# A change to a kernel

A Trainium2 kernel in raw Bass. Each change is traced through the code before it is run; then its result is given, and at the end why.

## The inputs

From the reference program:

~~~python
kernel_name = 'mk_gnn_preln_d4_gnn_r32_4b845e'
~~~

The reference program's inputs, by name, type and shape:

~~~text
x: float32 [50000, 128]
src: int32 [50000]
dst: int32 [50000]
edge_attr_10: float32 [50000, 10]
L0_gnn_W_ee: float32 [10, 128]
L0_gnn_b_ee: float32 [128]
L0_gnn_W_pre: float32 [384, 128]
L0_gnn_b_pre: float32 [128]
L0_gnn_W_post: float32 [1664, 128]
L0_gnn_b_post: float32 [128]
L0_gnn_W_lin: float32 [128, 128]
L0_gnn_b_lin: float32 [128]
L1_gnn_W_msg_1: float32 [128, 128]
L1_gnn_b_msg_1: float32 [128]
L1_gnn_W_msg_2: float32 [128, 128]
L1_gnn_b_msg_2: float32 [128]
L1_gnn_W_msg_3: float32 [128, 128]
L1_gnn_b_msg_3: float32 [128]
L1_gnn_W_att_1: float32 [256, 1]
L1_gnn_b_att_1: float32 [1]
L1_gnn_W_att_2: float32 [256, 1]
L1_gnn_b_att_2: float32 [1]
L1_gnn_W_att_3: float32 [256, 1]
L1_gnn_b_att_3: float32 [1]
L1_gnn_W_c1: float32 [256, 128]
L1_gnn_b_c1: float32 [128]
L1_gnn_W_c2: float32 [128, 128]
L1_gnn_b_c2: float32 [128]
L2_gnn_W: float32 [128, 128]
L2_gnn_b: float32 [128]
~~~

## The kernel

This version passes the check below. Parts that the changes do not touch are left out, as marked.

~~~python
from contextlib import ExitStack
import concourse.bass as bass
from concourse import mybir
F32 = mybir.dt.float32
BF16 = mybir.dt.bfloat16
I32 = mybir.dt.int32
U8 = mybir.dt.uint8
ALU = mybir.AluOpType
ACT = mybir.ActivationFunctionType
AX_X = mybir.AxisListType.X
P = 128
D = 128
# ... lines 13 to 15 left out
TPG = 4
# ... lines 17 to 19 left out
NPAD = GROUPS * ROWS
# ... lines 21 to 28 left out
(S_INV, S_HAS, S_LOG, S_ALOG, S_GCN, S_DINV, S_THIRD) = range(NSC)
assert LAST_P * TPG + (GROUPS - 1) * ROWS == N and GROUPS % 2 == 0
def pipeline(eng, *stages):
    stages = [s if isinstance(s, tuple) else (n, s) for n, s in enumerate(stages) if s is not None]
    depth = max(delay for delay, _ in stages)
    head = 2 + depth + (depth % 2)
    def peeled(steps):
        for t in steps:
            for s, stage in stages:
                if 0 <= t - s < GROUPS:
                    stage(t - s, (t - s) % 2, (t - s) // 2)
    peeled(range(head))
    with eng.Fori(head // 2, GROUPS // 2 - 1) as j:
        for v in range(2):
            for s, stage in stages:
                back, slot = (v - s) // 2, (v - s) % 2
                stage(j * 2 + (2 * back + slot), slot, j + back)
    peeled(range(GROUPS - 2, GROUPS + depth))
def at_start(g):
    return isinstance(g, int) and g < 2
def ready(eng, sem, g, per=1):
    eng.wait_ge(sem, (g + 1) * per)
def freed(eng, sem, g, per=1):
    if not at_start(g):
        eng.wait_ge(sem, (g - 1) * per)
def passed(eng, sem, g, per=1):
    if not (isinstance(g, int) and g == 0):
        eng.wait_ge(sem, g * per)
def landed(eng, sems, u, r, inc=16):
    eng.wait_ge(sems[u], (r + 1) * inc)
def drained(eng, sems, u, r, inc=16):
    if not (isinstance(r, int) and r == 0):
        eng.wait_ge(sems[u], r * inc)
def rows_of(table, g, cols=None):
    t = table[0:NPAD, :].rearrange("(g p k) d -> g p k d", p=P, k=TPG)
    return t[g] if isinstance(g, int) else t[bass.ds(g, 1)].rearrange("o p k d -> (o p) k d")
# ... lines 65 to 73 left out
class Chain:
    def __init__(self, eng, sem):
        self.eng, self.sem, self.n = eng, sem, 0
    def __call__(self, ins):
        self.n += 1
        ins.then_inc(self.sem, 1)
        self.eng.wait_ge(self.sem, self.n)
class Scope:
# ... lines 82 to 88 left out
    def sb(self, name, shape, dt=F32):
        return self.ctx.enter_context(self.nc.sbuf_tensor(f"{self.name}_{name}", shape, dt))
    def ps(self, name, shape, dt=F32):
        return self.ctx.enter_context(self.nc.psum_tensor(f"{self.name}_{name}", shape, dt))
    def sem(self, name):
        self.sems.append(self.nc.alloc_semaphore(f"{self.name}_{name}"))
        return self.sems[-1]
    def pair(self, name):
        return [self.sem(f"{name}{u}") for u in range(2)]
def build(nc, a, out):
    ctx = ExitStack()
    with ctx:
        R = Scope(nc, ctx, "r")
        dram = lambda name, shape, dt=F32: nc.dram_tensor(name, shape, dt).ap()
# ... lines 103 to 110 left out
        x2_tab = dram("x2_tab", (NPAD, D))
# ... lines 112 to 139 left out
        c_pre, c_post, c_m3, c_c2, c_gcn = (R.sb(n, [P, D]) for n in ("c_pre", "c_post", "c_m3", "c_c2", "c_gcn"))
        c_m1, c_m2, c_c1 = (R.sb(n, [P, 1]) for n in ("c_m1", "c_m2", "c_c1"))
        c_att = R.sb("c_att", [P, 4])
        with ExitStack() as c2:
# ... lines 144 to 146 left out
            before = S.sb("before", [P, P])
# ... lines 148 to 170 left out
            filled, loaded, built, chain, gchain = (S.sem(n) for n in ("filled", "loaded", "built", "chain", "gchain"))
# ... lines 172 to 243 left out
            turned, taken, mul, kept = (S.sem(n) for n in ("turned", "taken", "mul", "kept"))
# ... lines 245 to 312 left out
            hot, used, counted, scanned, logs = (S.sem(n) for n in ("hot", "used", "counted", "scanned", "logs"))
            with nc.Block() as block:
# ... lines 315 to 361 left out
                def _(act):
                    act.wait_ge(counted, 15)
                    act.activation(nsc[:, :, S_GCN, :], tmp[2][:, :, :], ACT.Sqrt).then_inc(logs, 1)
                    act.activation(nsc[:, :, S_DINV, :], tmp[1][:, :, :], ACT.Sqrt).then_inc(logs, 1)
# ... lines 366 to 386 left out
            hopped = S.sem("hopped")
# ... lines 388 to 395 left out
        class Norm:
            def __init__(self, S, src, dst):
# ... lines 398 to 403 left out
                self.sums, self.moments, self.root, self.inverse, self.scaled, self.done, self.held = (
                    S.sem(n) for n in ("ln_sums", "ln_moments", "ln_root", "ln_inverse", "ln_scaled", "ln_done",
                                        "ln_held"))
            def moments_of(self, v, g, u):
# ... lines 408 to 412 left out
                v.sem_inc(self.held, 1)
                for k in range(TPG):
                    ins = v.bn_aggr(self.mv[:, u, k, :], self.stats[:, u, k, :])
                ins.then_inc(self.moments, 1)
            def root_of(self, act, g, u):
                ready(act, self.moments, g)
                freed(act, self.inverse, g)
                act.activation(self.std[:, u, :], self.mv[:, u, :, 1], ACT.Sqrt, bias=eps[:, :]).then_inc(self.root, 1)
            def scale_of(self, v, g, u):
                ready(v, self.root, g)
                freed(v, self.done, g)
                v.reciprocal(self.scale[:, u, :], self.std[:, u, :]).then_inc(self.inverse, 1)
                ready(v, self.inverse, g)
                v.scalar_tensor_tensor(out=self.shift[:, u, :], in0=self.mv[:, u, :, 0], scalar=-1.0,
                                       in1=self.scale[:, u, :], op0=ALU.mult, op1=ALU.mult).then_inc(self.scaled, 1)
            def relu_of(self, act, g, u):
                ready(act, self.scaled, g)
                for k in range(TPG):
                    ins = act.activation(self.dst(u)[:, k, :], self.src(u)[:, k, :], ACT.Relu,
                                         scale=self.scale[:, u, k:k + 1], bias=self.shift[:, u, k:k + 1])
                ins.then_inc(self.done, 1)
        def flat(ap):
            return ap.rearrange("p k d -> p (k d)")
        def turn(pe, dst, src, done):
            for k in range(TPG):
                ins = pe.transpose(dst[:, k * P:(k + 1) * P], src[:, k, :], ident[:, :])
            ins.then_inc(done, 1)
# ... lines 440 to 442 left out
        def node_gather(pool, table, dst, index, stage, staged, got, sent, u, g):
            cols = index[:, g * TPG:(g + 1) * TPG] if isinstance(g, int) else index[:, bass.ds(g * TPG, TPG)]
            pool.tensor_copy(stage[:, u, :], cols).then_inc(staged, 1)
            ready(pool, staged, g)
            pool.sem_inc(sent, 1)
# ... lines 448 to 451 left out
        with ExitStack() as c2:
# ... lines 453 to 459 left out
            x_in, h_out, b_out = S.pair("x_in"), S.pair("h_out"), S.pair("b_out")
            turned, ht_there, prod, b_there = (S.sem(n) for n in ("turned", "ht_there", "prod", "b_there"))
            ln = Norm(S, lambda u: x[:, u], lambda u: h[:, u])
            with nc.Block() as block:
                @block.sync
                def _(sp):
                    def load(g, u, r):
                        freed(sp, ln.done, g)
                        if is_last(g):
                            sp.dma_start(x[0:LAST_P, u, :, :], tail_rows(a["x"])).then_inc(x_in[u], 16)
                        else:
                            t = a["x"][0:(GROUPS - 1) * ROWS, :].rearrange("(g p k) d -> g p k d", p=P, k=TPG)
                            t = t[g] if isinstance(g, int) else t[bass.ds(g, 1)].rearrange("o p k d -> (o p) k d")
                            sp.dma_start(x[:, u, :, :], t).then_inc(x_in[u], 16)
# ... lines 474 to 477 left out
                def _(v):
                    def moments(g, u, r):
                        landed(v, x_in, u, r)
                        ln.moments_of(v, g, u)
                    def scales(g, u, r):
                        ln.scale_of(v, g, u)
                    def take_turned(g, u, r):
# ... lines 485 to 491 stand in the diff
                        ln.root_of(act, g, u)
                    def relu(g, u, r):
                        drained(act, h_out, u, r)
                        freed(act, turned, g)
                        ln.relu_of(act, g, u)
                    def take_b(g, u, r):
                        ready(act, prod, g)
                        drained(act, b_out, u, r)
                        act.copy(flat(b[:, u]), pb[u][:, :]).then_inc(b_there, 1)
                    def store_h(g, u, r):
                        ready(act, ln.done, g)
                        act.dma_start(rows_of(h0_tab, g), h[:, u, :, :]).then_inc(h_out[u], 16)
# ... lines 504 to 510 stand in the diff
                        ready(pe, ln.done, g)
                        freed(pe, ht_there, g)
# ... lines 513 to 521 left out
        with ExitStack() as c2:
# ... lines 523 to 535 left out
            staged, sent, ea_turned, ea_there, msg, squared, bounds, held = (
                S.sem(n) for n in ("staged", "sent", "ea_turned", "ea_there", "msg", "squared", "bounds", "held"))
            scanned = [S.sem(f"scanned{q}") for q in range(4)]
            back = [S.sem(f"back{q}") for q in range(4)]
            taken = [S.sem(f"taken{q}") for q in range(4)]
            EA_FULL = E // P - (GROUPS - 1) * TPG
            EA_REST = E - (E // P) * P
            with nc.Block() as block:
                @block.gpsimd
                def _(pool):
                    def gather(g, u, r):
                        drained(pool, got, u, r, 16 * TPG)
                        pool.sem_inc(sent, 1)
                        freed(pool, msg, g)
                        pool.sem_inc(sent, 1)
# ... lines 551 to 569 left out
                def _(pe):
                    def turn_ea(g, u, r):
# ... lines 572 to 576 left out
                        pe.sem_inc(held, 1)
                        pe.transpose(pe_t[0:TPG * ED, :], ea[:, u].rearrange("p k d -> p (k d)"), ident[:, :])\
                            .then_inc(ea_turned, 1)
                    def messages(g, u, r):
# ... lines 581 to 589 left out
                    def turn_back(g, u, r):
                        for q in range(4):
                            pe.wait_ge(scanned[q], g + 2)
                            passed(pe, taken[q], g)
                            for k in range(TPG):
# ... lines 595 to 601 stand in the diff
                        v.memset(run[q][:, 1, ROWS - 1:ROWS], 0.0).then_inc(scanned[q], 1)
                    def scans(g, u, r):
                        m = keep[:, g * ROWS:(g + 1) * ROWS] if isinstance(g, int) else keep[:, bass.ds(g * ROWS, ROWS)]
                        ready(v, squared, g)
                        for q, (gate, data, op0, op1) in enumerate((
                                (m, pt[u][:, :], ALU.mult, ALU.add), (m, sq[:, u, :], ALU.mult, ALU.add),
                                (low[:, u, :], pt[u][:, :], ALU.add, ALU.max),
                                (high[:, u, :], pt[u][:, :], ALU.add, ALU.min))):
# ... lines 610 to 617 left out
                def _(act):
                    def take_ea(g, u, r):
# ... lines 620 to 622 left out
                    def gates(g, u, r):
# ... lines 624 to 627 left out
                        act.activation(high[:, u, :], m, ACT.Copy, scale=-BIG, bias=BIG).then_inc(bounds, 1)
                        ready(act, msg, g)
                        act.activation(sq[:, u, :], pt[u][:, :], ACT.Square).then_inc(squared, 1)
                    def take_back(g, u, r):
                        for q in range(4):
                            ready(act, back[q], g)
                            if q == 0:
                                drained(act, res_out, u, r)
                            act.copy(res[:, u, :, q, :], pr[q][:, :].rearrange("p (k d) -> p k d", k=TPG))\
                                .then_inc(taken[q], 1)
                    def store(g, u, r):
# ... lines 639 to 645 stand in the diff
        def scalar_of(g, which, k):
            if isinstance(g, int):
                return nsc[:, g, which, k:k + 1]
            return nsc[:, bass.ds(g, 1), which, k]
        def row_bc(ap):
            return ap.unsqueeze(1).to_broadcast([P, TPG, D])
        def gather_steps(pool, table, rows, index, stage, staged, got, sent, used):
            def gather(g, u, r):
                drained(pool, got, u, r, 16 * TPG)
                pool.sem_inc(sent, 1)
                used(pool, g)
                pool.sem_inc(sent, 1)
                node_gather(pool, table, rows[:, u], index, stage, staged, got, sent, u, g)
            return gather
        with ExitStack() as c2:
# ... lines 661 to 674 left out
            got, x_in, h_in, x_out, h_out = (S.pair(n) for n in ("got", "x_in", "h_in", "x_out", "h_out"))
            (staged, sent, turned, h0t_there, a_prod, a_biased, a_masked, means, sqs, squares, var_there, shifted, std_there, xc_there,
             q_turned, q_taken, prod, mix1, mix2, x1_there) = (S.sem(n) for n in (
                 "staged", "sent", "turned", "h0t_there", "a_prod", "a_biased", "a_masked", "means", "sqs", "squares",
                 "var_there", "shifted", "std_there", "xc_there", "q_turned", "q_taken", "prod", "mix1", "mix2", "x1_there"))
            relud, hop_staged, hop_taken = S.sem("relud"), S.sem("hop_staged"), S.sem("hop_taken")
# ... lines 681 to 683 left out
            ln = Norm(S, lambda u: x1[:, u], lambda u: h1[:, u])
            with nc.Block() as block:
                @block.gpsimd
                def _(pool):
                    gather = gather_steps(pool, e0_tab, agg, last_i, stage, staged, got, sent,
                                          lambda p, g: freed(p, q_turned, g, 4))
                    def add_bias(g, u, r):
                        landed(pool, x_in, u, r)
                        pool.sem_inc(sent, 1)
                        freed(pool, mix1, g)
                        pool.sem_inc(sent, 1)
                        pool.tensor_tensor(xc[:, u], x[:, u], row_bc(c_post[:, :]), ALU.add).then_inc(xc_there, 1)
# ... lines 696 to 699 left out
                def _(sp):
                    def load(g, u, r):
                        freed(sp, xc_there, g)
                        if is_last(g):
                            sp.dma_start(x[0:LAST_P, u, :, :], tail_rows(a["x"])).then_inc(x_in[u], 16)
                        else:
                            t = a["x"][0:(GROUPS - 1) * ROWS, :].rearrange("(g p k) d -> g p k d", p=P, k=TPG)
                            t = t[g] if isinstance(g, int) else t[bass.ds(g, 1)].rearrange("o p k d -> (o p) k d")
                            sp.dma_start(x[:, u, :, :], t).then_inc(x_in[u], 16)
                        freed(sp, turned, g)
                        sp.dma_start(h0[:, u, :, :], rows_of(h0_tab, g)).then_inc(h_in[u], 16)
# ... lines 711 to 755 left out
                def _(v):
                    def aggregates(g, u, r):
# ... lines 758 to 760 left out
                        v.tensor_tensor(am[:, :, :], pa[:, :].rearrange("p (k d) -> p k d", k=TPG), row_bc(c_pre[:, :]),
                                        ALU.add).then_inc(a_biased, 1)
                        landed(v, got, u, r, 16 * TPG)
                        v.tensor_tensor(mean[:, :, :], A[:, :, 0:D], scalars(g, S_INV), ALU.mult).then_inc(means, 1)
                        v.tensor_tensor(sq[:, :, :], A[:, :, D:2 * D], scalars(g, S_INV), ALU.mult).then_inc(sqs, 1)
                        ready(v, a_biased, g)
                        v.tensor_tensor(am[:, :, :], am[:, :, :], scalars(g, S_HAS), ALU.mult).then_inc(a_masked, 1)
                        ready(v, means, g)
                        freed(v, std_there, g)
                        v.tensor_tensor(var[:, u], mean[:, :, :], mean[:, :, :], ALU.mult).then_inc(squares, 1)
# ... lines 771 to 774 left out
                        v.tensor_tensor(A[:, :, 0:D], mean[:, :, :], am[:, :, :], ALU.add).then_inc(shifted, 1)
                        ready(v, squares, g)
                        v.tensor_tensor(var[:, u], sq[:, :, :], var[:, u], ALU.subtract).then_inc(var_there, 1)
                    def mix(g, u, r):
                        ready(v, prod, g)
                        ready(v, xc_there, g)
                        drained(v, x_out, u, r)
# ... lines 782 to 799 left out
                    def scales(g, u, r):
# ... lines 801 to 808 left out
                def _(act):
# ... lines 810 to 826 left out
                    def norm(g, u, r):
                        ln.root_of(act, g, u)
                        drained(act, h_out, u, r)
                        ln.relu_of(act, g, u)
                    def store(g, u, r):
                        ready(act, x1_there, g)
                        act.dma_start(rows_of(x1_tab, g), x1[:, u, :, :]).then_inc(x_out[u], 16)
                        ready(act, ln.done, g)
                        act.dma_start(rows_of(h1_tab, g), h1[:, u, :, :]).then_inc(h_out[u], 16)
                    pipeline(act, (1, take_agg), (0, take_h0t), (2, norm), (2, store), (0, std))
        with ExitStack() as c2:
# ... lines 838 to 847 left out
            turned, h1t_there, prod1, m1_there, prod2, m2_there, prod3, raw_there, d_there, msg_there, cleared = (
                S.sem(n) for n in ("turned", "h1t_there", "prod1", "m1_there", "prod2", "m2_there", "prod3",
                                   "raw_there", "d_there", "msg_there", "cleared"))
            with nc.Block() as block:
                @block.sync
                def _(sp):
                    def load(g, u, r):
                        freed(sp, turned, g)
                        sp.dma_start(h1[:, u, :, :], rows_of(h1_tab, g)).then_inc(h_in[u], 16)
# ... lines 857 to 860 left out
                def _(pe):
                    def turn_h(g, u, r):
# ... lines 863 to 865 left out
                    def first(g, u, r):
# ... lines 867 to 869 left out
                    def second(g, u, r):
# ... lines 871 to 873 left out
                    def third(g, u, r):
# ... lines 875 to 877 left out
                        for k in range(TPG):
                            rows = slice(k * P, (k + 1) * P)
                            pe.matmul(p4[u][:, k, :], h1t[:, u, rows], w_att[:, :], start=True, stop=True)
# ... lines 881 to 887 stand in the diff
                        ready(act, turned, g)
                        freed(act, prod3, g)
                        act.copy(h1t[:, u, :], pt[:, :]).then_inc(h1t_there, 1)
                    def relu1(g, u, r):
# ... lines 892 to 894 left out
                    def relu2(g, u, r):
# ... lines 896 to 898 left out
                    def relu3(g, u, r):
                        ready(act, raw_there, g)
                        drained(act, m_out, u, r)
                        act.activation(msg[:, u, :, 0:D], raw[:, u], ACT.Relu).then_inc(msg_there, 1)
                    def store(g, u, r):
                        ready(act, msg_there, g)
# ... lines 905 to 911 stand in the diff
                    v.memset(dlog[:, :, :, 3:4], 0.0).then_inc(cleared, 1)
                    def take(g, u, r):
                        ready(v, prod3, g)
                        freed(v, msg_there, g)
                        drained(v, m_out, u, r)
                        v.tensor_tensor(raw[:, u], p3[u][:, :].rearrange("p (k d) -> p k d", k=TPG),
                                        row_bc(c_m3[:, :]), ALU.add)
                        v.tensor_copy(msg[:, u, :, D:D + 3], p4[u][:, :, 0:3]).then_inc(raw_there, 1)
                        drained(v, d_out, u, r)
                        v.tensor_tensor(dlog[:, u, :, 0:3], p4[u][:, :, 3:6],
                                        c_att[:, 0:3].unsqueeze(1).to_broadcast([P, TPG, 3]), ALU.add).then_inc(d_there, 1)
                    pipeline(v, (2, take))
        with ExitStack() as c2:
# ... lines 925 to 939 left out
            (staged, dstaged, sent, logits, logits2, weights, scaled_there, cleared, held) = (
                S.sem(n) for n in ("staged", "dstaged", "sent", "logits", "logits2", "weights", "scaled_there", "cleared", "held"))
            turned = [S.sem(f"turned{j}") for j in range(4)]
            scanned = [S.sem(f"scanned{j}") for j in range(4)]
            back = [S.sem(f"back{j}") for j in range(4)]
            taken = [S.sem(f"taken{j}") for j in range(4)]
            with nc.Block() as block:
# ... lines 947 to 956 left out
                def _(v):
# ... lines 958 to 961 left out
                    def logits_of(g, u, r):
# ... lines 963 to 969 left out
                    def scale_rows(g, u, r):
# ... lines 971 to 973 left out
                        for k in range(TPG):
                            ins = v.tensor_tensor(scaled[:, u, k], rows[:, u, k, 0:D].unsqueeze(1).to_broadcast([P, 3, D]),
                                                  bc(weight[:, u, k, :], D), ALU.mult)
                        ins.then_inc(scaled_there, 1)
                    def scans(g, u, r):
                        m = keep[:, g * ROWS:(g + 1) * ROWS] if isinstance(g, int) else keep[:, bass.ds(g * ROWS, ROWS)]
                        for j in range(4):
                            ready(v, turned[j], g)
                            v.wait_ge(scanned[j], g + 1)
                            freed(v, back[j], g)
                            t, p = (run[j], pt[j]) if j < 3 else (runw, pw)
# ... lines 985 to 991 stand in the diff
                        ready(act, logits2, g)
                        freed(act, scaled_there, g)
                        freed(act, turned[3], g)
                        act.activation(weight[:, u], logit[:, u], ACT.Exp).then_inc(weights, 1)
                    def take_back(g, u, r):
                        for j in range(4):
                            ready(act, back[j], g)
                            if j == 0:
                                drained(act, res_out, u, r)
# ... lines 1001 to 1004 left out
                                act.copy(res[:, u, :, 3 * D:3 * D + 3], prw[:, :, 0:3]).then_inc(taken[3], 1)
                    def store(g, u, r):
# ... lines 1007 to 1013 stand in the diff
                        ready(pe, scaled_there, g)
                        for j in range(3):
# ... lines 1016 to 1018 left out
                        pe.sem_inc(held, 1)
# ... lines 1020 to 1022 left out
                    def turn_back(g, u, r):
# ... lines 1024 to 1030 left out
                        pe.wait_ge(scanned[3], g + 2)
                        passed(pe, taken[3], g)
                        pe.sem_inc(held, 1)
# ... lines 1034 to 1040 stand in the diff
        with ExitStack() as c2:
            S = Scope(nc, c2, "n2")
            x1, h1 = S.sb("x1", [P, 2, TPG, D]), S.sb("h1", [P, 2, TPG, D])
# ... lines 1044 to 1046 left out
            wsum = S.sb("wsum", [P, TPG, 3])
            winv = S.sb("winv", [P, TPG, 3])
# ... lines 1049 to 1064 stand in the diff
                def _(pool):
                    gather = gather_steps(pool, e1_tab, sums, last_i, stage, staged, got, sent,
                                          lambda p, g: freed(p, hn_there, g))
                    def add_bias(g, u, r):
                        landed(pool, x_in, u, r)
                        pool.sem_inc(sent, 1)
# ... lines 1071 to 1077 stand in the diff
                        freed(sp, x1c_there, g)
                        sp.dma_start(x1[:, u, :, :], rows_of(x1_tab, g)).then_inc(x_in[u], 16)
                        freed(sp, h_turned, g)
                        sp.dma_start(h1[:, u, :, :], rows_of(h1_tab, g)).then_inc(h_in[u], 16)
                    pipeline(sp, load)
                    end_of(sp, x_out)
                    end_of(sp, t_out)
                @block.vector
                def _(v):
                    def neighbours(g, u, r):
# ... lines 1088 to 1092 left out
                        third = nsc[:, g, S_THIRD, :] if isinstance(g, int) else nsc[:, bass.ds(g, 1), S_THIRD, :]\
                            .rearrange("p o k -> p (o k)")
                        v.tensor_tensor(wnode[:, :, :], winv[:, :, :], bc(third, 3), ALU.mult).then_inc(w_there, 1)
                        ready(v, w_there, g)
                        freed(v, n_turned, g)
                        for k in range(TPG):
                            ins = v.tensor_scalar(hn[:, u, k, :], sums[:, u, k, 0:D], wnode[:, k, 0:1], None, ALU.mult)
                        ins.then_inc(hn1, 1)
                        for j, (before_, after_) in ((1, (hn1, hn2)), (2, (hn2, hn_there))):
                            ready(v, before_, g)
                            for k in range(TPG):
                                ins = v.scalar_tensor_tensor(out=hn[:, u, k, :], in0=sums[:, u, k, j * D:(j + 1) * D],
                                                             scalar=wnode[:, k, j:j + 1], in1=hn[:, u, k, :],
                                                             op0=ALU.mult, op1=ALU.add)
                            ins.then_inc(after_, 1)
# ... lines 1108 to 1114 stand in the diff
                        ln.moments_of(v, g, u)
                    def scales(g, u, r):
                        ln.scale_of(v, g, u)
                    def gcn_rows(g, u, r):
                        ready(v, g_prod, g)
# ... lines 1120 to 1126 stand in the diff
                        ready(act, h_turned, g)
                        freed(act, u_prod, g)
# ... lines 1129 to 1131 left out
                    def relu_u(g, u, r):
                        ready(act, u_prod, g)
                        freed(act, o_prod, g)
                        act.activation(ut[:, u, :], pu[:, :], ACT.Relu, bias=c_c1[:, :]).then_inc(u_there, 1)
                    def norm(g, u, r):
                        ln.root_of(act, g, u)
                        freed(act, h2_turned, g)
                        ln.relu_of(act, g, u)
                    def take_h2(g, u, r):
                        ready(act, h2_turned, g)
# ... lines 1142 to 1153 stand in the diff
                        landed(pe, h_in, u, r)
                        passed(pe, h1t_there, g)
# ... lines 1156 to 1159 left out
                    def hidden(g, u, r):
                        ready(pe, hnt_there, g)
                        passed(pe, u_there, g)
                        pe.matmul(pu[:, :], w_c1a[:, :], h1t[:, u, :], start=True, stop=False)
                        pe.matmul(pu[:, :], w_c1b[:, :], hnt[:, u, :], start=False, stop=True).then_inc(u_prod, 1)
                    def output(g, u, r):
# ... lines 1166 to 1170 left out
                        ins.then_inc(o_prod, 1)
                    def turn_h2(g, u, r):
                        ready(pe, ln.done, g)
                        passed(pe, h2t_there, g)
                        turn(pe, pt2, h2[:, u], h2_turned)
                    def gcn(g, u, r):
                        ready(pe, h2t_there, g)
                        freed(pe, t2_there, g)
                        for k in range(TPG):
# ... lines 1180 to 1186 stand in the diff
                rows = S.sb("rows", [P, 2, TPG, D])
                scaled = S.sb("scaled", [P, 2, TPG, D])
# ... lines 1189 to 1194 left out
                staged, sent, weighted, turned, scanned, back, res_there, tot_there = (S.sem(n) for n in (
                    "staged", "sent", "weighted", "turned", "scanned", "back", "res_there", "tot_there"))
                with nc.Block() as block:
# ... lines 1198 to 1202 left out
                    def _(pe):
                        def turn_in(g, u, r):
                            if weights is not None:
                                ready(pe, weighted, g)
                            else:
                                landed(pe, got, u, r, 16 * TPG)
                            if not at_start(g):
                                pe.wait_ge(scanned, g)
                            turn(pe, pt[u], (rows if weights is None else scaled)[:, u], turned)
                        def turn_back(g, u, r):
                            pe.wait_ge(scanned, g + 2)
                            freed(pe, res_there if out_tab is not None else tot_there, g)
                            if out_tab is not None and sum_in is not None:
                                freed(pe, tot_there, g)
# ... lines 1217 to 1223 stand in the diff
                        def scan(g, u, r):
                            m = keep[:, g * ROWS:(g + 1) * ROWS] if isinstance(g, int) else keep[:, bass.ds(g * ROWS, ROWS)]
# ... lines 1226 to 1228 left out
                            v.tensor_tensor_scan(run[:, u, :], m, pt[u][:, :], run[:, 1 - u, ROWS - 1:ROWS],
                                                 ALU.mult, ALU.add).then_inc(scanned, 1)
                        def total(g, u, r):
                            landed(v, more_in, u, r)
                            drained(v, tot_out, u, r)
                            if out_tab is not None:
                                ready(v, res_there, g)
                                v.tensor_tensor(tot[:, u], res[:, u], more[:, u], ALU.add).then_inc(tot_there, 1)
# ... lines 1237 to 1243 stand in the diff
                            def weigh(g, u, r):
                                landed(act, got, u, r, 16 * TPG)
                                freed(act, turned, g)
                                for k in range(TPG):
                                    c = slice(g * TPG + k, g * TPG + k + 1) if isinstance(g, int) else bass.ds(g * TPG + k, 1)
                                    ins = act.activation(scaled[:, u, k, :], rows[:, u, k, :], ACT.Copy, scale=weights[:, c])
                                ins.then_inc(weighted, 1)
                            def take(g, u, r):
                                ready(act, back, g)
                                drained(act, res_out, u, r)
                                if sum_in is not None:
                                    freed(act, tot_there, g)
                                act.copy(flat(res[:, u]), pr[u][:, :]).then_inc(res_there, 1)
                            def store(g, u, r):
                                ready(act, res_there, g)
                                act.dma_start(edge_rows_of(out_tab, g), res[:, u, :, :]).then_inc(res_out[u], 16)
# ... lines 1260 to 1268 stand in the diff
                            freed(sp, tot_there, g)
                            sp.dma_start(more[:, u, :, :], edge_rows_of(sum_in, g)).then_inc(more_in[u], 16)
                        if sum_in is not None:
                            pipeline(sp, load)
                        if out_tab is not None:
                            end_of(sp, res_out)
                        if sum_in is not None:
                            end_of(sp, tot_out)
# ... lines 1277 to 1288 stand in the diff
                def _(pool):
                    gather = gather_steps(pool, e2_tab, e2, last_i, stage, staged, got, sent,
                                          lambda p, g: freed(p, sum1, g))
                    pipeline(pool, gather)
# ... lines 1293 to 1299 stand in the diff
                    pipeline(sp, load)
                    end_of(sp, z_out)
                    end_of(sp, y_out)
# ... lines 1303 to 1345 stand in the diff
        with ExitStack() as c2:
            S = Scope(nc, c2, "n4")
# ... lines 1348 to 1350 left out
            staged, sent, scaled, res_there = (S.sem(n) for n in ("staged", "sent", "scaled", "res_there"))
            with nc.Block() as block:
                @block.gpsimd
                def _(pool):
                    pipeline(pool, gather_steps(pool, a3_tab, e3, last_i, stage, staged, got, sent,
                                                lambda p, g: freed(p, scaled, g)))
                @block.vector
                def _(v):
                    def update(g, u, r):
                        landed(v, got, u, r, 16 * TPG)
                        v.tensor_tensor(s3[:, u], e3[:, u], scalars(g, S_DINV), ALU.mult).then_inc(scaled, 1)
                        ready(v, scaled, g)
                        landed(v, y_in, u, r)
                        drained(v, res_out, u, r)
                        v.scalar_tensor_tensor(out=res[:, u], in0=s3[:, u], scalar=0.25, in1=y[:, u],
                                               op0=ALU.mult, op1=ALU.add).then_inc(res_there, 1)
                    pipeline(v, update)
                @block.sync
                def _(sp):
                    def load(g, u, r):
                        freed(sp, res_there, g)
                        sp.dma_start(y[:, u, :, :], rows_of(y_tab, g)).then_inc(y_in[u], 16)
# ... lines 1373 to 1375 left out
                def _(act):
                    def store(g, u, r):
# ... lines 1378 to 1400 left out
~~~

## The check

Each version is built for the chip and then run in the instruction-level simulator with its race detector on. The run must end, and the outputs must be finite and agree with the reference within bounds. A version can fail by a data race, a semaphore race, a deadlock, NaN or inf, wrong values, a read of memory that it has not written, or a refusal by the build. The simulator fills memory that was never written with NaN and refuses most reads of bytes that still belong to an earlier tile.

## Change 1, to the kernel above

~~~diff
--- before.py
+++ after.py
@@ -485,7 +485,7 @@
                         ready(v, turned, g)
                         freed(v, prod, g)
                         v.tensor_copy(ht[:, u, :], pt[u][:, :]).then_inc(ht_there, 1)
-                    pipeline(v, (1, scales), (0, moments), (2, take_turned))
+                    pipeline(v, (1, scales), (2, take_turned), (0, moments))
                 @block.scalar
                 def _(act):
                     def root(g, u, r):
@@ -504,7 +504,7 @@
                     def store_b(g, u, r):
                         ready(act, b_there, g)
                         act.dma_start(rows_of(b0_tab, g), b[:, u, :, :]).then_inc(b_out[u], 16)
-                    pipeline(act, (1, relu), (0, root), (1, store_h), (2, take_b), (2, store_b))
+                    pipeline(act, (1, relu), (1, store_h), (3, take_b), (3, store_b), (0, root))
                 @block.tensor
                 def _(pe):
                     def turn_h(g, u, r):
@@ -595,7 +595,7 @@
                                 ins = pe.transpose(pr[q][:, k * P:(k + 1) * P], run[q][:, u, k * P:(k + 1) * P],
                                                    ident[:, :])
                             ins.then_inc(back[q], 1)
-                    pipeline(pe, turn_ea, messages, turn_back)
+                    pipeline(pe, (2, turn_back), (1, messages), (0, turn_ea))
                 @block.vector
                 def _(v):
                     for q in range(4):
@@ -639,7 +639,7 @@
                         ready(act, taken[3], g)
                         act.dma_start(edge_rows_of(e0_tab, g), res[:, u, :, :, :].rearrange("p k q d -> p k (q d)"))\
                             .then_inc(res_out[u], 16)
-                    pipeline(act, (0, take_ea), (1, gates), (2, take_back), (2, store))
+                    pipeline(act, (2, take_back), (2, store), (1, gates), (0, take_ea))
         def scalars(g, which):
             s = nsc[:, g, which, :] if isinstance(g, int) else nsc[:, bass.ds(g, 1), which, :].rearrange("p o k -> p (o k)")
             return bc(s, D)
@@ -881,7 +881,7 @@
                             ins = pe.matmul(p3[u][:, k * D:(k + 1) * D], m2t[:, u, rows], w_m3[:, :],
                                             start=True, stop=True)
                         ins.then_inc(prod3, 1)
-                    pipeline(pe, (0, turn_h), (2, third), (1, second), (0, first))
+                    pipeline(pe, (3, third), (2, second), (1, first), (0, turn_h))
                 @block.scalar
                 def _(act):
                     def take_h(g, u, r):
@@ -905,7 +905,7 @@
                         act.dma_start(rows_of(m1_tab, g), msg[:, u, :, :]).then_inc(m_out[u], 16)
                         ready(act, d_there, g)
                         act.dma_start(rows_of(d1_tab, g), dlog[:, u, :, :]).then_inc(d_out[u], 16)
-                    pipeline(act, (0, take_h), (1, relu2), (0, relu1), (2, relu3), (2, store))
+                    pipeline(act, (3, relu3), (3, store), (2, relu2), (1, relu1), (0, take_h))
                 @block.vector
                 def _(v):
                     v.memset(msg[:, :, :, D + 3:D + 4], 0.0)
@@ -985,7 +985,7 @@
                             n = P if j < 3 else 3
                             v.tensor_tensor_scan(t[:, u, :], m[0:n], p[:, :], t[:, 1 - u, ROWS - 1:ROWS],
                                                  ALU.mult, ALU.add).then_inc(scanned[j], 1)
-                    pipeline(v, logits_of, scale_rows, scans)
+                    pipeline(v, (1, scale_rows), (2, scans), (0, logits_of))
                 @block.scalar
                 def _(act):
                     def exps(g, u, r):
@@ -1007,7 +1007,7 @@
                         ready(act, taken[3], g)
                         act.dma_start(edge_rows_of(e1_tab, g), res[:, u, :, :]).then_inc(res_out[u], 16)
                     act.wait_ge(cleared, 1)
-                    pipeline(act, (0, exps), (2, take_back), (2, store))
+                    pipeline(act, (2, take_back), (2, store), (0, exps))
                 @block.tensor
                 def _(pe):
                     def turn_in(g, u, r):
@@ -1034,7 +1034,7 @@
                         for k in range(TPG):
                             ins = pe.transpose(prw[:, k, 0:3], runw[0:3, u, k * P:(k + 1) * P], ident[0:3, 0:3])
                         ins.then_inc(back[3], 1)
-                    pipeline(pe, turn_in, turn_back)
+                    pipeline(pe, (1, turn_back), (0, turn_in))
                 @block.sync
                 def _(sp):
                     end_of(sp, res_out)
@@ -1049,16 +1049,17 @@
             wnode = S.sb("wnode", [P, TPG, 3])
             hn = S.sb("hn", [P, 2, TPG, D])
             h1t, hnt, ut, h2t = (S.sb(n, [P, 2, ROWS]) for n in ("h1t", "hnt", "ut", "h2t"))
-            x2, h2, t2 = (S.sb(n, [P, 2, TPG, D]) for n in ("x2", "h2", "t2"))
+            x2, h2, t2, x2s = (S.sb(n, [P, 2, TPG, D]) for n in ("x2", "h2", "t2", "x2s"))
             pt, pn, pu, pt2 = (S.ps(n, [P, ROWS]) for n in ("pt", "pn", "pu", "pt2"))
             po = [S.ps(f"po{u}", [P, ROWS]) for u in range(2)]
             pg = [S.ps(f"pg{u}", [P, ROWS]) for u in range(2)]
             got, x_in, h_in, x_out, t_out = (S.pair(n) for n in ("got", "x_in", "h_in", "x_out", "t_out"))
             (staged, sent, w_floor, w_inv, w_there, hn1, hn2, hn_there, h_turned, n_turned, h1t_there, hnt_there, u_prod,
-             u_there, o_prod, x1c_there, x2_there, h2_turned, h2t_there, g_prod, t2_there) = (S.sem(n) for n in (
+             u_there, o_prod, x1c_there, x2_there, h2_turned, h2t_there, g_prod, t2_there,
+             x2s_there) = (S.sem(n) for n in (
                  "staged", "sent", "w_floor", "w_inv", "w_there", "hn1", "hn2", "hn_there", "h_turned", "n_turned",
                  "h1t_there", "hnt_there", "u_prod", "u_there", "o_prod", "x1c_there", "x2_there", "h2_turned",
-                 "h2t_there", "g_prod", "t2_there"))
+                 "h2t_there", "g_prod", "t2_there", "x2s_there"))
             ln = Norm(S, lambda u: x2[:, u], lambda u: h2[:, u])
             with nc.Block() as block:
                 @block.gpsimd
@@ -1071,7 +1072,13 @@
                         freed(pool, x2_there, g)
                         pool.sem_inc(sent, 1)
                         pool.tensor_tensor(x1c[:, u], x1[:, u], row_bc(c_c2[:, :]), ALU.add).then_inc(x1c_there, 1)
-                    pipeline(pool, gather, add_bias)
+                    def add_next_bias(g, u, r):
+                        ready(pool, x2_there, g)
+                        pool.sem_inc(sent, 1)
+                        drained(pool, x_out, u, r)
+                        pool.sem_inc(sent, 1)
+                        pool.tensor_tensor(x2s[:, u], x2[:, u], row_bc(c_gcn[:, :]), ALU.add).then_inc(x2s_there, 1)
+                    pipeline(pool, (3, add_next_bias), (1, add_bias), (0, gather))
                 @block.sync
                 def _(sp):
                     def load(g, u, r):
@@ -1108,7 +1115,7 @@
                     def update(g, u, r):
                         ready(v, o_prod, g)
                         ready(v, x1c_there, g)
-                        drained(v, x_out, u, r)
+                        freed(v, x2s_there, g)
                         freed(v, ln.done, g)
                         v.tensor_tensor(flat(x2[:, u]), flat(x1c[:, u]), po[u][:, :], ALU.add).then_inc(x2_there, 1)
                         ready(v, x2_there, g)
@@ -1120,7 +1127,7 @@
                         drained(v, t_out, u, r)
                         v.tensor_tensor(t2[:, u], pg[u][:, :].rearrange("p (k d) -> p k d", k=TPG), scalars(g, S_GCN),
                                         ALU.mult).then_inc(t2_there, 1)
-                    pipeline(v, (2, scales), (0, neighbours), (3, gcn_rows), (1, update))
+                    pipeline(v, (3, scales), (4, gcn_rows), (2, update), (0, neighbours))
                 @block.scalar
                 def _(act):
                     def take_in(g, u, r):
@@ -1142,12 +1149,12 @@
                         freed(act, g_prod, g)
                         act.copy(h2t[:, u, :], pt2[:, :]).then_inc(h2t_there, 1)
                     def store(g, u, r):
-                        ready(act, x2_there, g)
-                        act.dma_start(rows_of(x2_tab, g), x2[:, u, :, :]).then_inc(x_out[u], 16)
+                        ready(act, x2s_there, g)
+                        act.dma_start(rows_of(x2_tab, g), x2s[:, u, :, :]).then_inc(x_out[u], 16)
                     def store_t(g, u, r):
                         ready(act, t2_there, g)
                         act.dma_start(rows_of(t2_tab, g), t2[:, u, :, :]).then_inc(t_out[u], 16)
-                    pipeline(act, (2, norm), (2, store), (0, take_in), (2, take_h2), (3, store_t), (0, relu_u))
+                    pipeline(act, (4, take_h2), (4, store_t), (3, norm), (4, store), (1, relu_u), (0, take_in))
                 @block.tensor
                 def _(pe):
                     def turn_in(g, u, r):
@@ -1180,7 +1187,7 @@
                             ins = pe.matmul(pg[u][:, k * D:(k + 1) * D], h2t[:, u, k * P:(k + 1) * P], w_gcn[:, :],
                                             start=True, stop=True)
                         ins.then_inc(g_prod, 1)
-                    pipeline(pe, (1, output), (2, turn_h2), (0, turn_in), (2, gcn), (0, hidden))
+                    pipeline(pe, (4, gcn), (3, turn_h2), (2, output), (1, hidden), (0, turn_in))
         def edge_sums(name, table, index, weights, out_tab, sum_in=None, sum_out=None):
             with ExitStack() as c2:
                 S = Scope(nc, c2, name)
@@ -1217,7 +1224,7 @@
                             for k in range(TPG):
                                 ins = pe.transpose(pr[u][:, k * P:(k + 1) * P], run[:, u, k * P:(k + 1) * P], ident[:, :])
                             ins.then_inc(back, 1)
-                        pipeline(pe, turn_in, turn_back)
+                        pipeline(pe, (1, turn_back), (0, turn_in))
                     @block.vector
                     def _(v):
                         v.memset(run[:, 1, ROWS - 1:ROWS], 0.0).then_inc(scanned, 1)
@@ -1237,7 +1244,7 @@
                             else:
                                 ready(v, back, g)
                                 v.tensor_tensor(flat(tot[:, u]), pr[u][:, :], flat(more[:, u]), ALU.add).then_inc(tot_there, 1)
-                        pipeline(v, *([(0, scan)] + [(2, total)] * (sum_in is not None)))
+                        pipeline(v, *([(2, total)] * (sum_in is not None) + [(0, scan)]))
                     if True:
                         @block.scalar
                         def _(act):
@@ -1260,9 +1267,9 @@
                             def store_tot(g, u, r):
                                 ready(act, tot_there, g)
                                 act.dma_start(edge_rows_of(sum_out, g), tot[:, u, :, :]).then_inc(tot_out[u], 16)
-                            pipeline(act, *([(0, weigh)] * (weights is not None)
+                            pipeline(act, *([(3, store_tot)] * (sum_in is not None)
                                             + [(1, take), (1, store)] * (out_tab is not None)
-                                            + [(3, store_tot)] * (sum_in is not None)))
+                                            + [(0, weigh)] * (weights is not None)))
                     @block.sync
                     def _(sp):
                         def load(g, u, r):
@@ -1277,12 +1284,12 @@
         edge_sums("e2", t2_tab, src_i, None, e2_tab)
         with ExitStack() as c2:
             S = Scope(nc, c2, "n3")
-            e2, x2, t2, x2c, s2, x3, h3, z0, y = (S.sb(n, [P, 2, TPG, D]) for n in (
-                "e2", "x2", "t2", "x2c", "s2", "x3", "h3", "z0", "y"))
+            e2, x2, t2, s2, x3, h3, z0, y = (S.sb(n, [P, 2, TPG, D]) for n in (
+                "e2", "x2", "t2", "s2", "x3", "h3", "z0", "y"))
             stage = S.sb("stage", [P, 2, TPG], I32)
             got, x_in, t_in, z_out, y_out = (S.pair(n) for n in ("got", "x_in", "t_in", "z_out", "y_out"))
-            staged, sent, x2c_there, sum1, sum2, x3_there, z0_there, y_there = (S.sem(n) for n in (
-                "staged", "sent", "x2c_there", "sum1", "sum2", "x3_there", "z0_there", "y_there"))
+            staged, sent, sum1, sum2, x3_there, z0_there, y_there = (S.sem(n) for n in (
+                "staged", "sent", "sum1", "sum2", "x3_there", "z0_there", "y_there"))
             ln = Norm(S, lambda u: x3[:, u], lambda u: h3[:, u])
             with nc.Block() as block:
                 @block.gpsimd
@@ -1293,7 +1300,7 @@
                 @block.sync
                 def _(sp):
                     def load(g, u, r):
-                        freed(sp, x2c_there, g)
+                        freed(sp, x3_there, g)
                         sp.dma_start(x2[:, u, :, :], rows_of(x2_tab, g)).then_inc(x_in[u], 16)
                         freed(sp, sum1, g)
                         sp.dma_start(t2[:, u, :, :], rows_of(t2_tab, g)).then_inc(t_in[u], 16)
@@ -1303,43 +1310,43 @@
                 @block.vector
                 def _(v):
                     def update(g, u, r):
-                        landed(v, x_in, u, r)
-                        freed(v, x3_there, g)
-                        v.tensor_tensor(x2c[:, u], x2[:, u], row_bc(c_gcn[:, :]), ALU.add).then_inc(x2c_there, 1)
                         landed(v, got, u, r, 16 * TPG)
                         landed(v, t_in, u, r)
                         v.tensor_tensor(s2[:, u], e2[:, u], t2[:, u], ALU.add).then_inc(sum1, 1)
                         ready(v, sum1, g)
                         v.tensor_tensor(s2[:, u], s2[:, u], scalars(g, S_GCN), ALU.mult).then_inc(sum2, 1)
                         ready(v, sum2, g)
-                        ready(v, x2c_there, g)
+                        landed(v, x_in, u, r)
                         freed(v, ln.done, g)
                         freed(v, y_there, g)
-                        v.tensor_tensor(x3[:, u], s2[:, u], x2c[:, u], ALU.add).then_inc(x3_there, 1)
+                        v.tensor_tensor(x3[:, u], s2[:, u], x2[:, u], ALU.add).then_inc(x3_there, 1)
                         ready(v, x3_there, g)
                         ln.moments_of(v, g, u)
                     def scales(g, u, r):
                         ln.scale_of(v, g, u)
                     def outputs(g, u, r):
                         ready(v, ln.done, g)
-                        drained(v, z_out, u, r)
-                        v.tensor_tensor(z0[:, u], h3[:, u], scalars(g, S_DINV), ALU.mult).then_inc(z0_there, 1)
                         drained(v, y_out, u, r)
                         v.scalar_tensor_tensor(out=y[:, u], in0=h3[:, u], scalar=0.25, in1=x3[:, u],
                                                op0=ALU.mult, op1=ALU.add).then_inc(y_there, 1)
-                    pipeline(v, (1, scales), (0, update), (1, outputs))
+                    pipeline(v, (1, scales), (1, outputs), (0, update))
                 @block.scalar
                 def _(act):
                     def norm(g, u, r):
                         ln.root_of(act, g, u)
                         freed(act, y_there, g)
                         ln.relu_of(act, g, u)
+                        ready(act, ln.done, g)
+                        drained(act, z_out, u, r)
+                        for k in range(TPG):
+                            ins = act.activation(z0[:, u, k, :], h3[:, u, k, :], ACT.Copy, scale=scalar_of(g, S_DINV, k))
+                        ins.then_inc(z0_there, 1)
                     def store(g, u, r):
                         ready(act, z0_there, g)
                         act.dma_start(rows_of(z0_tab, g), z0[:, u, :, :]).then_inc(z_out[u], 16)
                         ready(act, y_there, g)
                         act.dma_start(rows_of(y_tab, g), y[:, u, :, :]).then_inc(y_out[u], 16)
-                    pipeline(act, (0, norm), (2, store))
+                    pipeline(act, (2, store), (0, norm))
         edge_sums("g1", z0_tab, src_i, None, r1_tab)
         edge_sums("g2", r1_tab, hop_i, hop_w, r2_tab, sum_in=r1_tab, sum_out=a2_tab)
         edge_sums("g3", r2_tab, hop_i, hop_w, None, sum_in=a2_tab, sum_out=a3_tab)
~~~

### Trace

1. The hunks in diff order.
 - First node block: V becomes `(1, scales), (2, take_turned), (0, moments)`; ACT moves `take_b` and `store_b` to delay 3 and `root` to last. No buffers change.
 - First edge block: the PE and ACT lists are reversed with the same delays (`pt`, `pr`, `res`).
 - Message block: PE becomes delays 3, 2, 1, 0 and ACT becomes `relu3`/`store` 3, `relu2` 2, `relu1` 1, `take_h` 0. V `take` stays at 2.
 - Attention edge block: V, ACT and PE lists are reordered.
 - n2: new SBUF `x2s` and semaphore `x2s_there`; Pool gains `add_next_bias`; `update` swaps its `x_out` wait for `x2s_there`; `store` sends `x2s`; the V, ACT and PE lists get new orders and delays.
 - `edge_sums`: the PE, V and ACT lists are reversed.
 - n3: `x2c` and its semaphore are removed; `load` is freed by `x3_there`; `z0` moves from V to ACT; V and ACT lists are reordered.

2. Scheduler rules. `pipeline` keeps the order in which tuples are listed: `for s, stage in stages: if 0 <= t - s < GROUPS: stage(t - s, ...)`. At step t a stage of delay s runs group t-s, and within a step the listed order is the issue order. Each engine has its own instruction stream, so a `wait_ge` holds everything behind it on that engine. For depth 4, `head` = 6, so steps 0 to 5 are peeled with integer g. The loop starts at t = 6, where g is at least 2, so `freed` always waiting there matches the peeled part.

3. First node block. Does V `scales(t-1)` meet its root? ACT issues `root(t-1)` last in its step t-1, behind `relu(t-2)` and `take_b(t-4)`. `relu(t-2)` needs `ln_scaled` of t-2, issued by V first in step t-1. `take_b(t-4)` needs `prod` of t-4, which rests on `take_turned(t-4)` at V step t-2. All of these precede V step t. PE's own list there is left out; no cycle shows in the printed lines.

4. First edge block. PE `turn_back(t-2)` waits `scanned[q]` at g+2, where the memset gives the first increment, so scan t-2 is needed. That rests on `messages(t-2)`, issued at PE step t-1, and ACT `gates(t-2)` at ACT step t-1. Before that gate, ACT step t-1 holds `take_back(t-3)`, which needs `turn_back(t-3)`, the first stage of PE step t-1. The chain runs backward in groups and closes.

5. Message block. ACT `relu3(t-3)` needs `raw_there`, from V `take(t-3)`, which needs `prod3` from PE `third(t-3)`. That needs `relu2(t-3)`, issued at ACT step t-1. ACT `take_h` waits `freed(act, prod3, g)`, which is third of t-2; PE issues this at step t+1, so is that a cycle? At ACT step t, `take_h(t)` waits for `third(t-2)`. PE step t+1 begins with it, and PE step t ends with `turn_h(t)`, needing only load and earlier takes as far as printed. `third(t-2)` needs `relu2(t-2)`, issued at ACT step t ahead of `take_h(t)`; PE's `first(t-1)` and `second(t-2)` before it need `take_h(t-1)` and `relu1(t-2)`, both earlier on ACT. It closes on printed lines.

6. n2 data. Who writes `x2s`? Pool, after `ready(pool, x2_there, g)` and `drained(pool, x_out, u, r)`. The store reads it after `ready(act, x2s_there, g)`. `x2` is overwritten by `update` only after `freed(v, x2s_there, g)` and `freed(v, ln.done, g)`, which cover both the Pool reader and the relu. All Pool operands are in SBUF, which the Trainium skill's GPSIMD page allows. The bytes are covered.

7. n2 Pool order. At step t Pool runs `add_next_bias(t-3)`, `add_bias(t-1)`, `gather(t)`. The first needs `update(t-3)`, whose `x1c_there` came from Pool step t-2 and whose gather is older. `add_bias(t-1)` needs `x2_there` of t-3, already met. This stream does not block itself.

8. n2 V against ACT. V lists `(3, scales), (4, gcn_rows), (2, update), (0, neighbours)`. ACT lists `(4, take_h2), (4, store_t), (3, norm), (4, store), (1, relu_u), (0, take_in)`. The question is whether V's `scales` and ACT's `norm` can meet when `store_t` stands between.
 - V step 3: `scales(0)` waits `ready(v, self.root, 0)`. ACT step 3 has no delay-4 stage yet, so it starts with `norm(0)`: root 0, then relu 0. This completes, and `ln_done` reaches 4's first trip's value of 1.
 - V step 4 begins with `scales(1)`, which waits `ln_root` >= 2.
 - ACT step 4 begins with `take_h2(0)`. It needs `h2_turned` 1 from PE `turn_h2(0)` at PE step 3, which needs `ln.done` 1; this passes.
 - ACT then issues `store_t(0)`: `ready(act, t2_there, g)`, that is `t2_there` >= 1.
 - `t2_there` is raised only by `gcn_rows`: `ALU.mult).then_inc(t2_there, 1)`. V issues `gcn_rows(0)` at step 4, behind `scales(1)`.
 - `ln_root` is raised only in `root_of`, called by `norm`. ACT issues `norm(1)` at step 4, behind `store_t(0)`.

9. Correction of a count in step 8: after `norm(0)`, `ln_done` is simply 1, since only the last of the four activations increments it. The cycle is unaffected: V waits for `ln_root` = 2 while ACT, its issuer, waits for `t2_there` = 1, whose issuer is V behind that wait. PE `gcn(0)` at step 4 can finish and raise `g_prod`, but in step 4 that releases only `gcn_rows(0)`, which V has not reached. At step 4, g is an integer and both `ready` calls are unconditional, so no start-up exemption applies.

10. Whether the earlier order escaped this: there ACT listed `norm` before `store_t`, so root of t-2 was issued ahead of the `t2_there` wait. The new list puts `store_t` first, and V keeps `scales` ahead of `gcn_rows`.

11. Remaining places. In `edge_sums`, ACT `store_tot(t-3)` first needs V `total(t-3)`, issued at V step t-1 ahead of its scan; it needs takes already issued where `out_tab` is given, and `back` from PE `turn_back(t-3)`, at step t-2, where `out_tab` is None. `x2` is freed by `x3_there`, its only reader's increment; `z0` is read on ACT after `z0_there`, and `h3` is held by ACT's wait for `z0_there` in `store(t-2)`, ahead of `norm(t)`, and by `y_there`. V step t `scales(t-1)` needs `norm(t-1)` root, behind `store(t-3)`, which needs `outputs(t-3)` at V step t-2. These close.

12. Weighing. The n2 cycle arises in the peeled head on every schedule, from semaphores with single producers. No data fault was found ahead of it in the printed lines. The forecast is that V and ACT stop in n2 at step 4 and never proceed.

Verdict before the run: it deadlocks (chance of passing: 3 in 100).

### Result

The version deadlocked.

~~~text
DeadlockException: Deadlock detected!
simulate(): machine quiescent with 8 timeline(s) still parked — deadlock:
  Core 0: DVE waits for ACT, ACT waits for DVE.
  The program has branches, so an instruction said to be still to come may never run.
  Core 0: DVE is stuck at I-5783 (Reciprocal, kernel.py:424): n2_ln_root (Sem134) is 1 and must be >= 2. ACT I-6222 (Activation, kernel.py:420) would add 1, but comes 1 instruction after I-6220, where ACT is stuck; 8 more instructions would add to it.
  Core 0: ACT is stuck at I-6220 (DMACopy, kernel.py:1156): n2_t2_there (Sem130) is 0 and must be >= 1. DVE I-5787 (TensorTensor, kernel.py:1128) would add 1, but comes 2 instructions after I-5783, where DVE is stuck; 9 more instructions would add to it.
  Core 0: PE is stuck at I-6526 (EventSemaphore, just before kernel.py:438): n2_ln_done (Sem137) is 1 and must be >= 2. ACT I-6227 (Activation, kernel.py:431) would add 1, but comes 5 instructions after I-6220, where ACT is stuck; 8 more instructions would add to it.
  Core 0: SP is stuck at I-10000 (FusedRegOps, just before kernel.py:1086): n2_x1c_there (Sem125) is 4 and must be >= 5. PL I-5414 (TensorTensor, kernel.py:1074) would add 1, but comes 5 instructions after I-5406, where PL is stuck; 5 more instructions would add to it.
  Core 0: PL is stuck at I-5406 (EventSemaphore, just before kernel.py:1080): n2_x2_there (Sem126) is 2 and must be >= 3. DVE I-5792 (TensorTensor, kernel.py:1120) would add 1, but comes 5 instructions after I-
~~~

## Trying a fix

Steps 8 and 9 found this. In the message, DVE I-5783 wants n2_ln_root 2, raised behind ACT I-6220, which wants n2_t2_there 1, raised by DVE I-5787. Change 1 set both lists; V must issue gcn_rows first, since take_h2 and gcn already lead ACT and PE.

~~~diff
--- before.py
+++ after.py
@@ -1128,5 +1128,5 @@
                         v.tensor_tensor(t2[:, u], pg[u][:, :].rearrange("p (k d) -> p k d", k=TPG), scalars(g, S_GCN),
                                         ALU.mult).then_inc(t2_there, 1)
-                    pipeline(v, (3, scales), (4, gcn_rows), (2, update), (0, neighbours))
+                    pipeline(v, (4, gcn_rows), (3, scales), (2, update), (0, neighbours))
                 @block.scalar
                 def _(act):
~~~

At step t, `take_h2(t-4)`, `gcn(t-4)` and `gcn_rows(t-4)` lead their engines, so `store_t(t-4)` passes and `norm(t-3)` can raise its root for `scales(t-3)`. Delays, buffers and wait counts stay the same. `update(t-2)` still precedes `neighbours(t)`. The n3 and `edge_sums` orders close on printed lines, but they have not run yet, so a hidden race or a left-out wait there is the remaining risk. It looks small. Chance of passing: 87 in 100.

The patched version passed the check.

The run confirms that swapping `gcn_rows` and `scales` ends the deadlock and that nothing behind it fails the check; it tested no hunk alone, and the patched version was not run on a chip. The patch cures the fault and adds no wait. It gives up only the listed order of those two V stages. "V must issue gcn_rows first" is too strong: by the code, ACT could instead list `norm` before `store_t` (not run).

## Why change 1 failed

The deciding rule is from the code: an engine runs its waits in listed order, so a stage that raises a semaphore must not stand behind a wait whose own producer needs that semaphore first. The Trainium skill (The Big Picture) says that engines synchronize only through semaphores, so a chip would hang too (not run).

Before the change V also listed `scales` ahead of `gcn_rows`, but ACT listed `(2, norm)` before `(3, store_t)`, so the root came first.

The trace in hindsight. Steps 8 and 9 decided it, and both hold. Step 10 correctly names the old ACT order as the protection. Step 1 is loose where it calls the ACT lists of the first edge block and of `edge_sums` reversed: `take_back` still stands before `store`, and `take` before `store`. Nothing in the verdict rests on that.

Step 3 rests partly on PE's left-out list, and step 5 on left-out waits in `first`, `second` and `third`; both steps say that they go by the printed lines. The patched version, which keeps those hunks, settles these doubts for the simulator. No second fault was claimed, and none showed.

To carry over. When the order or the delay of `pipeline` stages changes on engines that feed each other, list every wait in a step, not only each engine's first: here ACT's first stage, `take_h2(0)`, passed, and `store_t(0)` behind it did not. For each wait, find the stage that raises its semaphore and the waits ahead of that stage on its engine, across engines and steps. Check that no such chain leads back to the wait it began with.
